# A change to a kernel

A Trainium2 kernel in raw Bass. Each change is traced through the code before it is run; then its result is given, and at the end why.

## The inputs

From the reference program:

~~~python
kernel_name = 'mk_adaln_d1_jaxref_r4_f4c4b8'
_drawn_inputs = setup_inputs
def setup_inputs(seed: int=0):
    np.random.seed(seed)
    _w = jnp.asarray
    def _L0_attn_setup():
        import jax, jax.numpy as jnp
        import numpy as np
        B, N, D_IN, D_OUT, H = (2, 512, 256, 256, 16)
        HEAD_DIM = D_OUT // H
        key = jax.random.key(seed)
        ks = jax.random.split(key, 8)
        s = 0.02
        return {'x': jax.random.normal(ks[0], (B, N, D_IN), dtype=jnp.float32), 'Wq': jax.random.normal(ks[1], (D_IN, D_OUT), dtype=jnp.float32) * s, 'Wk': jax.random.normal(ks[2], (D_IN, D_OUT), dtype=jnp.float32) * s, 'Wv': jax.random.normal(ks[3], (D_IN, D_OUT), dtype=jnp.float32) * s, 'Wo': jax.random.normal(ks[4], (D_OUT, D_OUT), dtype=jnp.float32) * s, 'bo': jnp.zeros((D_OUT,), dtype=jnp.float32), 'w': jax.random.uniform(ks[5], (H,), dtype=jnp.float32), 'v': jax.random.uniform(ks[6], (H,), dtype=jnp.float32)}
    _L0_attn_in = _L0_attn_setup()
    def _L0_ffn_setup():
        import jax, jax.numpy as jnp
        import numpy as np
        B, S, D = (4, 1024, 256)
        DD = 4 * D
        N_EXPERTS = 8
        CAPACITY = 1.0
        LN_EPS = 1e-05
        key = jax.random.key(seed)
        ks = jax.random.split(key, 8)
        s1 = 1.0 / np.sqrt(D)
        s2 = 1.0 / np.sqrt(DD)
        return {'x': jax.random.normal(ks[0], (B, S, D), jnp.float32), 'gate_w': jax.random.normal(ks[1], (N_EXPERTS, D), jnp.float32) * 0.02, 'ln_w': jnp.ones((D,), jnp.float32), 'ln_b': jnp.zeros((D,), jnp.float32), 'fc1s': jax.random.normal(ks[2], (N_EXPERTS, DD, D), jnp.float32) * s1, 'b1s': jax.random.normal(ks[3], (N_EXPERTS, DD), jnp.float32) * s1, 'fc2s': jax.random.normal(ks[4], (N_EXPERTS, D, DD), jnp.float32) * s2, 'b2s': jax.random.normal(ks[5], (N_EXPERTS, D), jnp.float32) * s2}
    _L0_ffn_in = _L0_ffn_setup()
    _L0_c = _w((lambda *s: np.random.randn(*s).astype(np.float32) * 0.05)(2, 256))
    _L0_wmod = _w((lambda *s: np.random.randn(*s).astype(np.float32) * 0.05)(256, 6 * 256) * 256 ** (-0.5))
    _d = {'L0_attn_x': _L0_attn_in['x'], 'L0_attn_Wq': _L0_attn_in['Wq'], 'L0_attn_Wk': _L0_attn_in['Wk'], 'L0_attn_Wv': _L0_attn_in['Wv'], 'L0_attn_Wo': _L0_attn_in['Wo'], 'L0_attn_bo': _L0_attn_in['bo'], 'L0_attn_w': _L0_attn_in['w'], 'L0_attn_v': _L0_attn_in['v'], 'L0_ffn_gate_w': _L0_ffn_in['gate_w'], 'L0_ffn_ln_w': _L0_ffn_in['ln_w'], 'L0_ffn_ln_b': _L0_ffn_in['ln_b'], 'L0_ffn_fc1s': _L0_ffn_in['fc1s'], 'L0_ffn_b1s': _L0_ffn_in['b1s'], 'L0_ffn_fc2s': _L0_ffn_in['fc2s'], 'L0_ffn_b2s': _L0_ffn_in['b2s'], 'L0_c': _L0_c, 'L0_wmod': _L0_wmod}
    _x0 = _d['L0_attn_x']
    _d['L0_attn_x'] = jax.random.normal(jax.random.fold_in(jax.random.key(seed), 1), (2, 2048, 256), dtype=_x0.dtype)
    del _x0
    return _d
def setup_inputs(seed=0):
    import zlib
    import numpy as np
    out = dict(_drawn_inputs(seed))
    spreads = {'L0_attn_bo': (0.0, 0.322), 'L0_ffn_ln_w': (1.0, 0.6), 'L0_ffn_ln_b': (0.0, 2.0)}
    factors = {'L0_attn_Wq': 8.0,
     'L0_attn_Wk': 8.0,
     'L0_attn_Wv': 8.0,
     'L0_attn_Wo': 8.0,
     'L0_attn_w': 8.0,
     'L0_attn_v': 8.0,
     'L0_ffn_b1s': 49.429,
     'L0_ffn_b2s': 64.0}
    for name, (base, spread) in spreads.items():
        noise = np.random.default_rng([zlib.crc32(name.encode()), seed]).standard_normal(out[name].shape)
        drawn = base * np.exp(spread * noise) if base else spread * noise
        out[name] = jnp.asarray(drawn.astype(out[name].dtype))
    for name, factor in factors.items():
        out[name] = (out[name] * factor).astype(out[name].dtype)
    return out
~~~

## The kernel

This version passes the check below. Parts that the changes do not touch are left out, as marked.

~~~python
from contextlib import ExitStack
import concourse.bass as bass
from concourse import mybir
F32 = mybir.dt.float32
BF16 = mybir.dt.bfloat16
I32 = mybir.dt.int32
U32 = mybir.dt.uint32
ALU = mybir.AluOpType
ACT = mybir.ActivationFunctionType
AX = mybir.AxisListType
P = 128
B, N, D = 2, 2048, 256
H = 16
HD = D // H
TOK = B * N
NT = TOK // P
BT = N // P
KC = D // P
E = 8
F = 4 * D
FC = F // P
CAP = TOK // E
EC = CAP // P
# ... lines 24 to 31 left out
C_ID, C_DIAG, C_FULL, C_SAME, C_BELOW, C_IOTA, C_TILE, C_ROW = (128 * i for i in range(8))
C_ROW = C_TILE + NT * E
C_W = C_ROW + NT * E
def adaln_block(nc, x, c_t, wmod, wq, wk, wv, wo, bo, dist_w, dist_v, gate_t, ln_w, ln_b,
                fc1_t, b1, fc2_t, b2, consts, out, debug=None):
    ctx = ExitStack()
    with ctx:
        def sb(name, shape, dt=F32):
            return ctx.enter_context(nc.sbuf_tensor(name, shape, dt))
        def ps(name, shape, dt=F32):
            return ctx.enter_context(nc.psum_tensor(name, shape, dt))
# ... lines 43 to 55 left out
        region_p = sb("region_p", [P, 2048])
# ... lines 57 to 64 left out
        same_expert = bconst[:, C_SAME:C_SAME + P]
        rows_before = bconst[:, C_BELOW:C_BELOW + P]
# ... lines 67 to 82 left out
        loaded = [ctx.enter_context(nc.semaphore("loaded0")), ctx.enter_context(nc.semaphore("loaded1"))]
# ... lines 84 to 94 left out
        with ExitStack() as st, nc.Block() as block:
            sem = lambda name: st.enter_context(nc.semaphore(name))
# ... lines 97 to 109 left out
            psum_xt = st.enter_context(nc.psum_tensor("psum_xt", [P, KC, GW], F32))
            psum_proj = st.enter_context(nc.psum_tensor("psum_proj", [P, PB, GW], F32))
            psum_rows = st.enter_context(nc.psum_tensor("psum_rows", [P, 2, D], F32))
            psum_val = st.enter_context(nc.psum_tensor("psum_val", [P, 2, 2, D], F32))
# ... lines 114 to 127 left out
            cs = st.enter_context(nc.sbuf_tensor("cs", [P, 4, KC, B], F32))
            dw_sb = st.enter_context(nc.sbuf_tensor("dw_sb", [P, 4], F32))
            bo_sb = st.enter_context(nc.sbuf_tensor("bo_sb", [P, D], F32))
            stats = st.enter_context(nc.sbuf_tensor("stats", [P, NT, 6], F32))
# ... lines 132 to 162 left out
            def _(pool):
                pool.dma_start(ident[:, :], consts[:, C_ID:C_ID + P]).then_inc(ld_ident, 16)
                for c in range(4):
                    if c:
                        pool.wait_ge(dist_iota, c)
                    nc.gpsimd.iota(dist[32 * c:32 * c + 32, :], [[-1, DQ]], base=N - 1 - c * DQ, channel_multiplier=0,
# ... lines 169 to 181 left out
                for u in range(4 * NG):
                    pool.wait_ge(part2, u + 1)
                    nc.gpsimd.tensor_tensor(parts[u % SPLITS][:, 2, :], rest[:, u % SPLITS, :], parts[u % SPLITS][:, 1, :],
                                            ALU.subtract).then_inc(part3, 1)
# ... lines 186 to 246 left out
            def _(dve):
                steps = [0]
                def step(ins):
                    steps[0] += 1
                    ins.then_inc(dve_step, 1)
                    dve.wait_ge(dve_step, steps[0])
                def silu():
# ... lines 254 to 256 left out
                    step(nc.vector.tensor_tensor(cs[:, 1, :, :], cs[:, 0, :, :], cs[:, 3, :, :], ALU.mult))
                    dve.sem_inc(silu_done, 1)
                    nc.vector.tensor_copy(silu_bc, cs[:, 1, :, :].unsqueeze(3).to_broadcast([P, KC, B, P])).then_inc(silu_done, 1)
                def distances():
                    dve.wait_ge(ld_dist, 32)
                    step(nc.vector.tensor_scalar(dw_sb[:, 3:4], dw_sb[:, 0:1], -1.0, None, ALU.mult))
# ... lines 263 to 274 left out
                def normed_tiles(g):
# ... lines 276 to 281 left out
                    for t in range(g * LN_GROUP, (g + 1) * LN_GROUP):
                        last = nc.vector.tensor_scalar(xn[:, t % 8, :], xs[:, t, :], moments[:, t, 0:1], rstd[:, t:t + 1],
                                                       ALU.subtract, ALU.mult)
                    last.then_inc(xn_done, 1)
                def transposed(g):
# ... lines 287 to 289 left out
                    nc.vector.tensor_scalar(ht[:, 1, g * GW:(g + 1) * GW], psum_xt[:, 1, :],
                                            modt[:, 3, g // (NG // B):g // (NG // B) + 1],
                                            modt[:, 1, g // (NG // B):g // (NG // B) + 1], ALU.mult, ALU.add).then_inc(ht1_done, 1)
                def remainder(u):
# ... lines 294 to 300 left out
                    nc.vector.tensor_tensor(a, b_, c_, ALU.subtract).then_inc(rest1, 1)
                def factors():
                    dve.wait_ge(dist_exp, 2)
                    step(nc.vector.tensor_scalar(dw_sb[:, 2:3], dw_sb[:, 2:3], 1.0, 1.0 / HD ** 0.5, ALU.add, ALU.mult))
                    step(nc.vector.tensor_scalar_add(dist, dist, 1.0))
                    step(nc.vector.reciprocal(dist, dist))
                    step(nc.vector.tensor_scalar(dist, dist, dw_sb[:, 2:3], None, ALU.mult))
                    nc.vector.memset(dist[96:P, N - 3 * DQ:DQ], 0.0).then_inc(dist_done, 1)
                def gate_rows(n):
# ... lines 310 to 312 left out
                    nc.vector.tensor_scalar(gtmp[:, 0, :], raw, 0.0, 2.0, ALU.is_ge, ALU.mult)
                    step(nc.vector.tensor_scalar(gtmp[:, 1, :], raw, -1.0, 0.25, ALU.mult, ALU.max))
# ... lines 315 to 320 left out
                    step(nc.vector.scalar_tensor_tensor(dst, gtmp[:, 0, :], -1.0, gtmp[:, 1, :], ALU.add, ALU.mult))
                    if i == 0:
                        dve.wait_ge(ld_rest, 16 * N_REST)
                        dve.wait_ge(ld_bo, 16)
                        for k in range(KC):
                            nc.vector.tensor_tensor(wo_gated[:, b, k, :], wo_sb[:, k, :], attn_gate[:, b, :], ALU.mult)
                        nc.vector.tensor_tensor(bo_gated[:, b, :], bo_sb[:, :], attn_gate[:, b, :], ALU.mult)
# ... lines 328 to 418 left out
def attention(nc, o):
    region_a, region_o, region_p = (o[k] for k in ("region_a", "region_o", "region_p"))
# ... lines 421 to 474 left out
    with ExitStack() as st, nc.Block() as block:
        sem = lambda name: st.enter_context(nc.semaphore(name))
# ... lines 477 to 484 left out
        score_ps = st.enter_context(nc.psum_tensor("score_ps", [P, SB, SW], F32))
        turn_ps = st.enter_context(nc.psum_tensor("turn_ps", [P, 2, 4 * P], F32))
        pv_ps = st.enter_context(nc.psum_tensor("pv_ps", [P, 2, 2 * P], F32))
        back_ps = st.enter_context(nc.psum_tensor("back_ps", [P, 4, P], F32))
        maxima = st.enter_context(nc.sbuf_tensor("maxima", [P, 5, NTL], F32))
        csum = st.enter_context(nc.sbuf_tensor("csum", [P, B, BT, HD + 1], F32))
        crec = st.enter_context(nc.sbuf_tensor("crec", [P, B, BT], F32))
# ... lines 492 to 660 left out
        def _(dve):
# ... lines 662 to 665 left out
            def scale(s, h):
# ... lines 667 to 688 left out
                nc.vector.tensor_tensor_reduce(out=row, in0=src, in1=factors[:, b, u0:u0 + (hi - lo) * P], scale=1.0,
                                               scalar=start, op0=ALU.mult, op1=ALU.max,
                                               accum_out=maxima[:, place, n:n + 1]).then_inc(scaled_x if act_s else scaled_y, 1)
            def shift(n, h):
# ... lines 693 to 696 left out
                nc.vector.tensor_scalar(row, row, 0.0, top(n), ALU.max, ALU.subtract).then_inc(shifted, 1)
            def emit(what, j, h):
# ... lines 699 to 703 left out
                elif what == "back":
                    b, c = j // 4, j % 4
                    dve.wait_ge(back_done, h * NC + (j + 1))
                    nc.vector.tensor_reduce(csum[:, b, 4 * c:4 * c + 4, :],
                                            back_ps[:, :, :].rearrange("p q (j r) -> p q r j", r=VW)[:, :, 0:HD + 1, :],
                                            AX.X, ALU.add).then_inc(summed, 1)
                else:
# ... lines 711 to 714 left out
                    ordered = [v.rearrange("p (m r w) d -> p r m w d", r=2, w=2)
                               for v in (csum[:, b, :, 0:HD], crec[:, b, :].unsqueeze(2).to_broadcast([P, BT, HD]))]
                    for r in range(2):
# ... lines 718 to 720 left out
                        nc.vector.tensor_tensor(dst, *parts, ALU.mult)
            over_heads(dve, emit, lead_in_tiles, tile_program)
        @block.gpsimd
        def _(pool):
            def emit(what, n, h):
# ... lines 726 to 730 left out
                if small(n):
                    wait_scaled(pool, n, h)
                    pool.sem_inc(passed_pool, 1)
                    row = rows[hi][:, lo * P:hi * P]
                    nc.gpsimd.tensor_scalar(row, row, 0.0, top(n), ALU.max, ALU.subtract).then_inc(shifted_small, 1)
                    pool.wait_ge(shifted_small, h * NSM + small_to[n])
                else:
                    pool.wait_ge(shifted, h * (NTL - NSM) + (n + 1 - small_to[n]))
                pool.sem_inc(passed_pool, 1)
                block = rows[hi][:, (hi - 1) * P:hi * P]
                nc.gpsimd.affine_select(out=block, in_=block, pattern=[[-1, P]], compare_op=ALU.is_ge, fill=MASKED,
                                        base=P - 1, channel_multiplier=-1).then_inc(masked, 1)
            def shift_x(n, lo, hi, h):
                wait_scaled(pool, n, h)
                pool.sem_inc(passed_pool, 1)
                nc.gpsimd.tensor_scalar(maxima[:, 4, n:n + 1], top(n), -1.0, 0.0, ALU.mult, ALU.add).then_inc(negated, 1)
                pool.wait_ge(negated, h * NXT + x_tiles_to[n])
                pool.sem_inc(passed_pool, 1)
                row = rows[hi][:, 0:lo * P]
                nc.gpsimd.tensor_scalar(row, row, maxima[:, 4, n:n + 1], 1.0, ALU.add, ALU.mult).then_inc(shifted_x, 1)
            over_heads(pool, emit, lead_in_tiles, tile_program)
def mixture(nc, o):
    g_ = lambda *names: [o[k] for k in names]
    x, out, normed, fc1_t, fc2_t, b2 = g_("x", "out", "normed", "fc1_t", "fc2_t", "b2")
    xs, context, ident, gates, gate_sb = g_("xs", "context", "ident", "gates", "gate_sb")
    wo_gated, bo_gated, lnw_sb, lnb_sb, b1_sb = g_("wo_gated", "bo_gated", "lnw_sb", "lnb_sb", "b1_sb")
    same_expert, rows_before, tile_of, row_of, iota_row = g_("same_expert", "rows_before", "tile_of", "row_of", "iota_row")
    region_a, region_v, region_s, region_t, region_o, region_p, region_x = g_(
        "region_a", "region_v", "region_s", "region_t", "region_o", "region_p", "region_x")
    GT = 4
    G = NT // GT
    GB = G // B
    T2 = NT // 2
# ... lines 764 to 770 stand in the diff
        xb_done, ctx_turned, ctxt_done, proj_done = sem("xb_done"), sem("ctx_turned"), sem("ctxt_done"), sem("proj_done")
        x2_done, rstd1_done, z_done, h2_done, rstd2_done = sem("x2_done"), sem("rstd1_done"), sem("z_done"), sem("h2_done"), sem("rstd2_done")
        h2_turned, h2t_done, gate_mm, gate_saved, gate_back, logits_done = (
            sem("h2_turned"), sem("h2t_done"), sem("gate_mm"), sem("gate_saved"), sem("gate_back"), sem("logits_done"))
        gbh_done, base_done, normed_done = sem("gbh_done"), sem("base_done"), sem("normed_done")
        st_out, st_normed, st_scores = sem("st_out"), sem("st_normed"), sem("st_scores")
        dve_step, cleared = sem("dve_step2"), sem("cleared2")
        centred, exped, scores_done, scores_turned = sem("centred"), sem("exped"), sem("scores_done"), sem("scores_turned")
        counted, totalled, places_done, places_turned = sem("counted"), sem("totalled"), sem("places_done"), sem("places_turned")
        onehot_done, tokens_mm, tokens_done, idx_moved = sem("onehot_done"), sem("tokens_mm"), sem("tokens_done"), sem("idx_moved")
        ld_weights, gathered = [sem("ld_weights0"), sem("ld_weights1")], [sem("gathered0"), sem("gathered1")]
        idx_copied, y_turned, yt_done = sem("idx_copied"), sem("y_turned"), sem("yt_done")
        fc1_mm, gelu_done, fc2_mm, o_done, scattered = sem("fc1_mm"), sem("gelu_done"), sem("fc2_mm"), sem("o_done"), sem("scattered")
        sum_done, kept_done, gw_step, bits_set = sem("sum_done"), sem("kept_done"), sem("gw_step"), sem("bits_set")
        var_done, sqrt_done = [sem("var1_done"), sem("var2_done")], [sem("sqrt1_done"), sem("sqrt2_done")]
        passed_pool = sem("passed_pool2")
        bank = [st.enter_context(nc.psum_tensor(f"bank{i}", [P, 512], F32)) for i in range(8)]
        ctx_ps, h2_ps, gate_ps, small_ps = bank[0:2], bank[2:4], bank[6], bank[7]
        proj_ps = [bank[4 + i][:, :].rearrange("p (t d) -> p t d", d=D) for i in range(2)]
        y_ps, fc1_ps, fc2_ps = bank[0:2], bank[2:4], bank[4:6]
        ctxt = region_s[:, 0:2048].rearrange("p (i k t) -> p i k t", i=2, k=KC)
        h2t = region_s[:, 2048:4096].rearrange("p (i k t) -> p i k t", i=2, k=KC)
        h2 = region_a[:, :].rearrange("p (t d) -> p t d", d=D)
        base = region_v[:, :].rearrange("p (t d) -> p t d", d=D)
        nrm = context
        stats = region_t[:, 0:NT * 6].rearrange("p (t s) -> p t s", s=6)
        mom = region_t[:, 192:192 + 2 * NT * 2].rearrange("p (l t s) -> p l t s", l=2, s=2)
        rst = region_t[:, 320:320 + 2 * NT].rearrange("p (l t) -> p l t", l=2)
        nmr = region_t[:, 384:384 + 2 * NT].rearrange("p (l t) -> p l t", l=2)
        gate_t_sb = region_t[:, 512:512 + 2 * P].rearrange("p (i t) -> p i t", i=2)
        scores = region_t[:, 1024:1024 + COLS].rearrange("p (h t e) -> p h t e", h=2, e=E)
        row_stat = region_t[:, 1280:1280 + 2 * NT].rearrange("p (i t) -> p i t", i=2)
# ... lines 803 to 811 stand in the diff
        place_i = region_p[:, 0:3 * COLS].bitcast(I32).rearrange("p (i c) -> p i c", i=3)
        high_hot = region_t[:, 2048:4096].bitcast(BF16).rearrange("p (r c) -> p r c", r=HIGH)
        low_hot = region_o[:, :].bitcast(BF16).rearrange("p (r c) -> p r c", r=LOW)
# ... lines 815 to 821 stand in the diff
        kept = st.enter_context(nc.sbuf_tensor("kept", [P, 2, B, EC], F32))
        w1_sb = [region_x[:, i * 4096:i * 4096 + 2048].rearrange("p (k f) -> p k f", k=KC) for i in range(2)]
        w2_sb = [region_x[:, i * 4096 + 2048:(i + 1) * 4096].rearrange("p (f d) -> p f d", d=D) for i in range(2)]
        hidden = region_a[:, 0:4096].rearrange("p (f t) -> p f t", f=FC)
        yt = region_a[:, 4096:6144].rearrange("p (i k t) -> p i k t", i=2, k=KC)
        o_sb = region_a[:, 6144:8192].rearrange("p (i c d) -> p i c d", i=2, c=EC)
# ... lines 828 to 833 stand in the diff
                emit(2 * n + 1, n, 1, True, True)
            emit(E - 2, E // 2 - 1, 0, True, False)
            emit(E - 1, E // 2 - 1, 1, False, False)
        def at(e, base=0):
            return bass.ds(e + base, 1) if not isinstance(e, int) else slice(e + base, e + base + 1)
        @block.sync
        def _(sp):
            XQ = NT // 4
            for i in range(4):
                sp.dma_start(xs[:, i * XQ:(i + 1) * XQ, :],
                             x[i * XQ * P:(i + 1) * XQ * P, :].rearrange("(t p) d -> p t d", p=P)).then_inc(ld_x[i], 16)
            for g in range(G):
                t0, t1 = g * GT, (g + 1) * GT
                sp.wait_ge(base_done, g + 1)
                sp.dma_start(out[t0 * P:t1 * P, :].rearrange("(t p) d -> p t d", p=P), base[:, t0:t1, :]).then_inc(st_out, 16)
                sp.wait_ge(normed_done, g + 1)
                sp.dma_start(normed[t0 * P:t1 * P, 0:D].rearrange("(t p) d -> p t d", p=P), nrm[:, t0:t1, :]).then_inc(st_normed, 16)
            def load(e, i):
                src = fc1_t[at(e), :, :]
                sp.dma_start(w1_sb[i], src.rearrange("o (k p) f -> p (o k) f", p=P)).then_inc(ld_weights[i], 16)
                src = fc2_t[at(e), :, :]
                sp.dma_start(w2_sb[i], src.rearrange("o (f p) d -> p (o f) d", p=P)).then_inc(ld_weights[i], 16)
                src = b2[at(e), :]
                sp.dma_start(b2_sb[:, i, :], bass.AP(tensor=src.tensor, offset=src.offset, ap=[[0, P], [1, D]])).then_inc(ld_weights[i], 16)
            sp.wait_ge(st_out, 16 * G)
            for i in range(2):
                load(i, i)
            sp.wait_ge(scores_done, 1)
            for half in range(2):
                sp.dma_start(normed[:, D:NW].rearrange("(t h p) e -> h p t e", h=2, p=P)[half], scores[:, half, :, :]).then_inc(st_scores, 16)
            sp.wait_ge(tokens_done, 1)
            for j in range(P // LOW):
                sp.dma_start(idx_all[j * LOW:(j + 1) * LOW, :, :], idx_low[:, :, j * EC:(j + 1) * EC]).then_inc(idx_moved, 16)
# ... lines 867 to 872 left out
        def _(pe):
            for s in range(G + 5):
# ... lines 875 to 889 left out
                        for k in range(KC):
                            last = nc.tensor.matmul(proj_ps[i // 2][:, i % 2, :], ctxt[:, g % 2, k, i * P:(i + 1) * P],
                                                    wo_gated[:, g // GB, k, :], start=(k == 0), stop=(k == KC - 1))
                    last.then_inc(proj_done, 1)
                if 0 <= s - 3 < G:
                    g = s - 3
                    pe.wait_ge(h2_done, g + 1)
                    for k in range(KC):
                        if g:
                            pe.wait_ge(h2t_done, KC * (g - 1) + k + 1)
                        for i in range(GT):
                            last = nc.tensor.transpose(h2_ps[k][:, i * P:(i + 1) * P], h2[:, g * GT + i, k * P:(k + 1) * P], ident[:, :])
                        last.then_inc(h2_turned, 1)
                if 0 <= s - 4 < G:
                    g = s - 4
                    pe.wait_ge(h2t_done, KC * (g + 1))
                    if g:
                        pe.wait_ge(gate_saved, g)
                    else:
                        pe.wait_ge(cleared, 1)
                    for k in range(KC):
                        for i in range(GT):
                            last = nc.tensor.matmul(gate_ps[32 * i:32 * i + E, 0:P], gate_sb[:, k, :],
                                                    h2t[:, g % 2, k, i * P:(i + 1) * P], start=(k == 0), stop=(k == KC - 1))
                    last.then_inc(gate_mm, 1)
                if 0 <= s - 5:
                    g = s - 5
                    pe.wait_ge(gate_saved, g + 1)
                    if g:
                        pe.wait_ge(logits_done, g)
                    nc.tensor.transpose(small_ps[:, 0:P], gate_t_sb[:, g % 2, :], ident[:, :]).then_inc(gate_back, 1)
            pe.wait_ge(scores_done, 1)
            for half in range(2):
# ... lines 923 to 934 stand in the diff
            last.then_inc(places_turned, 1)
            pe.wait_ge(onehot_done, 3)
            for e in range(E):
                for t in range(NT):
                    c = t * E + e
                    last = nc.tensor.matmul(bank[5][0:LOW, e * 2 * HIGH:(e + 1) * 2 * HIGH], low_hot[:, :, c],
                                            token_of[:, :, :, c], start=(t == 0), stop=(t == NT - 1))
                last.then_inc(tokens_mm, 1)
            def turn(n, i):
                pe.wait_ge(gathered[i], n * (16 * EC) + 16 * EC)
                for k in range(KC):
                    for c in range(EC):
                        last = nc.tensor.transpose(y_ps[k][:, c * P:(c + 1) * P], y_sb[:, i, c, k * P:(k + 1) * P], ident[:, :])
                    last.then_inc(y_turned, 1)
            def emit(e, n, i, ahead, gathers):
                pe.wait_ge(ld_weights[i], n * 48 + 48)
                pe.wait_ge(yt_done, e * KC + KC)
                for f in range(FC):
                    pe.wait_ge(gelu_done, e * FC + (f + 1))
                    for k in range(KC):
                        last = nc.tensor.matmul(fc1_ps[f % 2][:, :], w1_sb[i][:, k, f * P:(f + 1) * P], yt[:, i, k, :],
                                                start=(k == 0), stop=(k == KC - 1))
                    last.then_inc(fc1_mm, 1)
                if ahead:
                    turn(n + i, 1 - i)
                for c in range(EC):
                    pe.wait_ge(sum_done, e * EC + (c + 1))
                    for f in range(FC):
                        if c == 0 and f >= FC - 2:
                            pe.wait_ge(gelu_done, e * FC + (f + 3))
                        last = nc.tensor.matmul(fc2_ps[c % 2][:, 0:D], hidden[:, f, c * P:(c + 1) * P], w2_sb[i][:, f, :],
                                                start=(f == 0), stop=(f == FC - 1))
# ... lines 967 to 970 left out
        def _(act):
# ... lines 972 to 975 left out
            for s in range(G + 5):
# ... lines 977 to 993 left out
                if 0 <= s - 2 < G:
                    g = s - 2
                    act.wait_ge(rstd1_done, g + 1)
                    for t in range(g * GT, (g + 1) * GT):
                        last = nc.scalar.activation(h2[:, t, :], xs[:, t, :], ACT.Identity, bias=nmr[:, 0, t:t + 1], scale=rst[:, 0, t:t + 1])
                    last.then_inc(z_done, 1)
                if 0 <= s - 4 < G:
                    g = s - 4
                    act.wait_ge(gate_mm, g + 1)
                    if g >= 2:
                        act.wait_ge(gate_back, g - 1)
                    nc.scalar.copy(gate_t_sb[:, g % 2, :], gate_ps[:, 0:P]).then_inc(gate_saved, 1)
                if 0 <= s - 3 < G:
                    g = s - 3
                    act.wait_ge(rstd2_done, g + 1)
                    for t in range(g * GT, (g + 1) * GT):
                        last = nc.scalar.activation(nrm[:, t, :], h2[:, t, :], ACT.Identity, bias=nmr[:, 1, t:t + 1], scale=rst[:, 1, t:t + 1])
                    last.then_inc(normed_done, 1)
            act.wait_ge(centred, 1)
            nc.scalar.activation(scores[:, :, :, :], scores[:, :, :, :], ACT.Exp).then_inc(exped, 1)
            def emit(e, n, i, ahead, gathers):
                for f in range(FC):
                    act.wait_ge(fc1_mm, e * FC + (f + 1))
                    nc.scalar.activation(hidden[:, f, :], fc1_ps[f % 2][:, :], ACT.Gelu_apprx_tanh,
                                         bias=b1_sb[:, at(e), f].rearrange("p o -> p o")).then_inc(gelu_done, 1)
            over_experts(act, emit)
        @block.vector
        def _(dve):
            dve.sem_inc(sum_done, 2)
            steps = [0]
            def step(ins):
                steps[0] += 1
                ins.then_inc(dve_step, 1)
# ... lines 1027 to 1033 stand in the diff
                    last = nc.vector.bn_stats(stats[:, t, :], src[:, t, :])
                step(last)
                for t in range(t0, t1):
                    last = nc.vector.bn_aggr(mom[:, lvl, t, :], stats[:, t, :])
                step(last)
                nc.vector.tensor_scalar_add(rst[:, lvl, t0:t1], mom[:, lvl, t0:t1, 1], EPS).then_inc(var_done[lvl], 1)
            def rest_of_norm(lvl, g, done):
                t0, t1 = g * GT, (g + 1) * GT
                dve.wait_ge(sqrt_done[lvl], g + 1)
                step(nc.vector.reciprocal(rst[:, lvl, t0:t1], rst[:, lvl, t0:t1]))
                nc.vector.scalar_tensor_tensor(nmr[:, lvl, t0:t1], mom[:, lvl, t0:t1, 0], -1.0, rst[:, lvl, t0:t1], ALU.mult, ALU.mult).then_inc(done, 1)
            for s in range(G + 5):
                if 0 <= s - 2 < G:
                    rest_of_norm(0, s - 2, rstd1_done)
                if 0 <= s - 3 < G:
                    rest_of_norm(1, s - 3, rstd2_done)
                if 0 <= s - 1 < G:
                    g = s - 1
                    t0, t1 = g * GT, (g + 1) * GT
                    dve.wait_ge(proj_done, g + 1)
                    dve.wait_ge(xb_done, g + 1)
                    nc.vector.tensor_tensor(xs[:, t0:t0 + 2, :], xs[:, t0:t0 + 2, :], proj_ps[0], ALU.add)
                    nc.vector.tensor_tensor(xs[:, t0 + 2:t1, :], xs[:, t0 + 2:t1, :], proj_ps[1], ALU.add).then_inc(x2_done, 1)
                    dve.wait_ge(x2_done, g + 1)
                    norm(0, g, xs)
                if 0 <= s - 2 < G:
                    g = s - 2
                    b, t0, t1 = g // GB, g * GT, (g + 1) * GT
                    dve.wait_ge(z_done, g + 1)
                    step(nc.vector.tensor_tensor(h2[:, t0:t1, :], h2[:, t0:t1, :], gates[:, b, 1, :].unsqueeze(1).to_broadcast([P, GT, D]), ALU.mult))
                    nc.vector.tensor_tensor(h2[:, t0:t1, :], h2[:, t0:t1, :], gates[:, b, 0, :].unsqueeze(1).to_broadcast([P, GT, D]), ALU.add).then_inc(h2_done, 1)
                    dve.wait_ge(h2_done, g + 1)
                    norm(1, g, h2)
                if 0 <= s - 5:
                    g = s - 5
                    dve.wait_ge(gate_back, g + 1)
                    nc.vector.tensor_copy(scores[:, :, 2 * g:2 * g + 2, :].rearrange("p h t e -> p t h e"),
                                          small_ps[:, 0:P].rearrange("p (t h r) -> p t h r", t=2, h=2)[:, :, :, 0:E]).then_inc(logits_done, 1)
            dve.wait_ge(logits_done, G)
# ... lines 1073 to 1114 stand in the diff
            nc.vector.tensor_scalar(place_i[:, 1, :], place_i[:, 0, :], LOW.bit_length() - 1, None, ALU.arith_shift_right)
            step(nc.vector.tensor_scalar(place_i[:, 2, :], place_i[:, 0, :], LOW - 1, None, ALU.bitwise_and))
            nc.vector.tensor_copy(high, place_i[:, 1, :])
            step(nc.vector.tensor_scalar_add(low, place_i[:, 2, :], 1.0))
            for r in range(HIGH):
                last = nc.vector.tensor_scalar(high_hot[:, r, :], high, float(r + 1), None, ALU.is_equal)
            step(last)
            for i, part in enumerate((tile_of, row_of)):
                nc.vector.tensor_tensor(token_of[:, i, :, :], high_hot, part.unsqueeze(1).to_broadcast([P, HIGH, COLS]),
                                        ALU.mult).then_inc(onehot_done, 1)
            for r in range(LOW):
                last = nc.vector.tensor_scalar(low_hot[:, r, :], low, float(r + 1), None, ALU.is_equal)
            last.then_inc(onehot_done, 1)
            dve.wait_ge(tokens_mm, E)
            found_ps = bank[5][0:LOW, 0:E * 2 * HIGH].rearrange("p (e s r) -> p e s r", e=E, s=2)
            step(nc.vector.tensor_scalar(idx_f, found_ps[:, :, 0, :], float(P), None, ALU.mult))
            nc.vector.tensor_tensor(idx_low[:, :, :], idx_f, found_ps[:, :, 1, :], ALU.add).then_inc(tokens_done, 1)
            dve.wait_ge(idx_moved, 16 * (P // LOW))
            nc.vector.tensor_scalar(sides[:, 0, :, :], idx_all[:, :, :], float(N), None, ALU.is_lt)
            step(nc.vector.tensor_scalar(sides[:, 1, :, :], idx_all[:, :, :], float(N), None, ALU.is_ge))
            def normed_in(e, i):
                for k in range(KC):
                    dve.wait_ge(y_turned, e * KC + (k + 1))
                    nc.vector.tensor_scalar(yt[:, i, k, :], y_ps[k][:, :], lnw_sb[:, k:k + 1], lnb_sb[:, k:k + 1],
                                            ALU.mult, ALU.add).then_inc(yt_done, 1)
            def emit(e, n, i, ahead, gathers):
                dve.wait_ge(gathered[i], n * (16 * EC) + 16 * EC)
                for b in range(B):
                    last = nc.vector.tensor_tensor(kept[:, i, b, :], y_sb[:, i, :, at(e, D)].rearrange("p c o -> p (c o)"),
                                                   sides[:, b, at(e), :].rearrange("p o c -> p (o c)"), ALU.mult)
                last.then_inc(kept_done, 1)
                dve.wait_ge(kept_done, e + 1)
                for c in range(EC):
                    last = nc.vector.tensor_scalar(gw[:, c, :], gates[:, 0, 2, :], kept[:, i, 0, c:c + 1], None, ALU.mult)
                last.then_inc(gw_step, 1)
                dve.wait_ge(gw_step, e * 2 + 1)
                for c in range(EC):
                    last = nc.vector.scalar_tensor_tensor(gw[:, c, :], gates[:, 1, 2, :], kept[:, i, 1, c:c + 1], gw[:, c, :], ALU.mult, ALU.add)
                last.then_inc(gw_step, 1)
                if ahead:
                    normed_in(e + 1, 1 - i)
                for c in range(EC):
                    dve.wait_ge(fc2_mm, e * EC + (c + 1))
                    if c == 0:
                        dve.wait_ge(ld_weights[i], n * 48 + 48)
                    nc.vector.tensor_tensor(o_sb[:, i, c, :], fc2_ps[c % 2][:, 0:D], b2_sb[:, i, :], ALU.add).then_inc(sum_done, 1)
                    dve.wait_ge(sum_done, e * EC + (c + 3))
                    if c == 0:
                        dve.wait_ge(gw_step, e * 2 + 2)
                    nc.vector.tensor_tensor(o_sb[:, i, c, :], o_sb[:, i, c, :], gw[:, c, :], ALU.mult).then_inc(o_done, 1)
            normed_in(0, 0)
# ... lines 1166 to 1173 stand in the diff
                    t0, t1 = g * GT, (g + 1) * GT
                    if g % 2 == 0:
                        pool.wait_ge(ld_x[g // 2], 16)
                    nc.gpsimd.tensor_tensor(xs[:, t0:t1, :], xs[:, t0:t1, :], bo_gated[:, g // GB, :].unsqueeze(1).to_broadcast([P, GT, D]),
                                            ALU.add).then_inc(xb_done, 1)
                if s >= 3:
                    g = s - 3
                    t0, t1 = g * GT, (g + 1) * GT
                    pool.wait_ge(h2_done, g + 1)
                    nc.gpsimd.tensor_tensor(base[:, t0:t1, :], h2[:, t0:t1, :], gates[:, g // GB, 2, :].unsqueeze(1).to_broadcast([P, GT, D]),
                                            ALU.mult).then_inc(gbh_done, 1)
                    pool.wait_ge(gbh_done, g + 1)
                    nc.gpsimd.tensor_tensor(base[:, t0:t1, :], base[:, t0:t1, :], xs[:, t0:t1, :], ALU.add).then_inc(base_done, 1)
            def gather(e, i):
                nc.gpsimd.tensor_copy(idx_cur[:, i, :], idx_all[:, at(e), :].rearrange("p o c -> p (o c)")).then_inc(idx_copied, 1)
                pool.wait_ge(idx_copied, e + 1)
                pool.sem_inc(passed_pool, 1)
                for c in range(EC):
                    nc.gpsimd.indirect_dma_start(y_sb[:, i, c, :], None, normed,
                                                 bass.IndirectOffsetOnAxis(ap=idx_cur[:, i, c:c + 1], axis=0)).then_inc(gathered[i], 16)
            def emit(e, n, i, ahead, gathers):
                for c in range(EC):
                    pool.wait_ge(o_done, e * EC + (c + 1))
                    pool.sem_inc(passed_pool, 1)
                    nc.gpsimd.indirect_dma_start(out, bass.IndirectOffsetOnAxis(ap=idx_cur[:, i, c:c + 1], axis=0),
                                                 o_sb[:, i, c, :], None, compute_op=ALU.add).then_inc(scattered, 16)
                pool.wait_ge(scattered, e * (16 * EC) + 16 * EC)
                pool.sem_inc(passed_pool, 1)
                if gathers:
                    gather(e + 2, i)
            pool.wait_ge(idx_moved, 16 * (P // LOW))
            pool.wait_ge(st_normed, 16 * G)
            pool.wait_ge(st_scores, 32)
# ... lines 1207 to 1210 left out
def kernel(L0_attn_x, L0_attn_Wq, L0_attn_Wk, L0_attn_Wv, L0_attn_Wo, L0_attn_bo, L0_attn_w, L0_attn_v,
# ... lines 1212 to 1226 left out
    col = np.arange(NT * E)
    consts[:, C_TILE:C_TILE + NT * E] = (2 * (col // E % (NT // 2)) + col // (NT * E // 2))[None, :]
# ... lines 1229 to 1253 left out
~~~

## The check

Each version is built for the chip and then run in the instruction-level simulator with its race detector on. The run must end, and the outputs must be finite and agree with the reference within bounds. A version can fail by a data race, a semaphore race, a deadlock, NaN or inf, wrong values, a read of memory that it has not written, or a refusal by the build. The simulator fills memory that was never written with NaN and refuses most reads of bytes that still belong to an earlier tile.

## Change 1, to the kernel above

~~~diff
--- before.py
+++ after.py
@@ -764,7 +764,8 @@
     COLS = NT * E
     LOW = 32
     HIGH = CAP // LOW
-    BITS = 30
+    DIGITS = 15
+    TRIES = 3
     with ExitStack() as st, nc.Block() as block:
         sem = lambda name: st.enter_context(nc.semaphore(name))
         ld_x = [sem(f"ld_x2_{i}") for i in range(4)]
@@ -803,9 +804,11 @@
         def tokens(i):
             return region_p[:, i * 256:(i + 1) * 256]
         scores_t, above, equal, chosen, run, zeros, trash = (tokens(i) for i in range(7))
-        found = st.enter_context(nc.sbuf_tensor("found", [P, 4], I32))
-        bits = st.enter_context(nc.sbuf_tensor("bits", [P, BITS], I32))
-        count_b = st.enter_context(nc.sbuf_tensor("count_b", [P, 4], BF16))
+        found = st.enter_context(nc.sbuf_tensor("found", [P, 2 + 2 * TRIES], I32))
+        threshold, digit_found = found[:, 0:1], found[:, 1:2]
+        candidates, next_ones = found[:, 2:2 + TRIES], found[:, 2 + TRIES:2 + 2 * TRIES]
+        bits = st.enter_context(nc.sbuf_tensor("bits", [P, DIGITS, TRIES], I32))
+        count_b = st.enter_context(nc.sbuf_tensor("count_b", [P, 2 * TRIES + 4], BF16))
         count_f = st.enter_context(nc.sbuf_tensor("count_f", [P, 4], F32))
         high = region_t[:, 1536:1536 + COLS // 2].bitcast(BF16)
         low = region_t[:, 1664:1664 + COLS // 2].bitcast(BF16)
@@ -815,7 +818,7 @@
         token_of = region_s[:, :].bitcast(BF16).rearrange("p (s r c) -> p s r c", r=HIGH, s=2)
         idx_low = st.enter_context(nc.sbuf_tensor("idx_low", [LOW, E, HIGH], U32))
         idx_f = region_t[0:LOW, 1792:1792 + E * HIGH].rearrange("p (e r) -> p e r", e=E)
-        powers = st.enter_context(nc.sbuf_tensor("powers", [P, BITS], I32))
+        powers = st.enter_context(nc.sbuf_tensor("powers", [P, DIGITS, TRIES], I32))
         idx_all = st.enter_context(nc.sbuf_tensor("idx_all", [P, E, EC], U32))
         idx_cur = st.enter_context(nc.sbuf_tensor("idx_cur", [P, 2, EC], U32))
         sides = st.enter_context(nc.sbuf_tensor("sides", [P, B, E, EC], F32))
@@ -828,6 +831,9 @@
         y_sb = region_v[:, 0:2 * EC * NW].rearrange("p (i c w) -> p i c w", i=2, c=EC)
         b2_sb = region_v[:, 4096:4096 + 2 * D].rearrange("p (i d) -> p i d", i=2)
         gw = region_v[:, 5120:5120 + EC * D].rearrange("p (c d) -> p c d", c=EC)
+        ABOVE, EQUAL, CHOSEN = (2 * TRIES + m for m in range(3))
+        def tries(i):
+            return slice(i % 2 * TRIES, (i % 2 + 1) * TRIES)
         def over_experts(eng, emit):
             with eng.Fori(0, E // 2 - 1) as n:
                 emit(2 * n, n, 0, True, True)
@@ -923,12 +929,14 @@
                 last = nc.tensor.transpose(small_ps[:, half * P:(half + 1) * P],
                                            scores[:, half, :, :].rearrange("p t e -> p (t e)"), ident[:, :])
             last.then_inc(scores_turned, 1)
-            for i in range(BITS + 1):
+            for i in range(DIGITS + 1):
                 pe.wait_ge(counted, i + 1)
-                nc.tensor.matmul(gate_ps[:, i % 2:i % 2 + 1], same_expert, count_b[:, i % 2:i % 2 + 1], start=True, stop=True).then_inc(totalled, 1)
+                cols = tries(i) if i < DIGITS else slice(ABOVE, ABOVE + 1)
+                nc.tensor.matmul(gate_ps[:, cols], same_expert, count_b[:, cols], start=True, stop=True).then_inc(totalled, 1)
             for i in range(2):
-                pe.wait_ge(counted, BITS + 2 + i)
-                nc.tensor.matmul(gate_ps[:, 2 + i:3 + i], rows_before, count_b[:, 2 + i:3 + i], start=True, stop=True).then_inc(totalled, 1)
+                pe.wait_ge(counted, DIGITS + 2 + i)
+                col = (EQUAL, CHOSEN)[i]
+                nc.tensor.matmul(gate_ps[:, col:col + 1], rows_before, count_b[:, col:col + 1], start=True, stop=True).then_inc(totalled, 1)
             pe.wait_ge(places_done, 1)
             for half in range(2):
                 last = nc.tensor.transpose(small_ps[:, half * P:(half + 1) * P], chosen[:, half * P:(half + 1) * P], ident[:, :])
@@ -1027,7 +1035,7 @@
                 dve.wait_ge(dve_step, steps[0])
             nc.vector.memset(gate_ps[:, :], 0.0).then_inc(cleared, 1)
             dve.wait_ge(bits_set, 2)
-            nc.vector.tensor_tensor(bits[:, :], bits[:, :], powers[:, :], ALU.logical_shift_left)
+            nc.vector.tensor_tensor(bits[:, :, :], bits[:, :, :], powers[:, :, :], ALU.logical_shift_left)
             def norm(lvl, g, src):
                 t0, t1 = g * GT, (g + 1) * GT
                 for t in range(t0, t1):
@@ -1073,42 +1081,47 @@
             every = scores[:, :, :, :].rearrange("p h t e -> p (h t) e")
             step(nc.vector.tensor_reduce(row_stat[:, 0, :], every, AX.X, ALU.max))
             nc.vector.tensor_tensor(every, every, row_stat[:, 0, :].unsqueeze(2).to_broadcast([P, NT, E]), ALU.subtract).then_inc(centred, 1)
-            nc.vector.memset(found[:, 0:1], 0)
+            nc.vector.memset(threshold, 0)
             nc.vector.memset(zeros, 0.0)
             dve.wait_ge(exped, 1)
             step(nc.vector.tensor_reduce(row_stat[:, 0, :], every, AX.X, ALU.add))
             step(nc.vector.reciprocal(row_stat[:, 1, :], row_stat[:, 0, :]))
             nc.vector.tensor_tensor(every, every, row_stat[:, 1, :].unsqueeze(2).to_broadcast([P, NT, E]), ALU.mult).then_inc(scores_done, 1)
-            step(nc.vector.tensor_copy(found[:, 1:2], bits[:, BITS - 1:BITS]))
+            step(nc.vector.tensor_copy(candidates, bits[:, DIGITS - 1, :]))
             dve.wait_ge(scores_turned, 1)
             step(nc.vector.tensor_copy(scores_t, small_ps[:, 0:2 * P]))
-            for i in range(BITS):
-                bit = BITS - 1 - i
-                nc.vector.tensor_scalar(trash, scores_t, found[:, 1:2].bitcast(F32), None, ALU.is_ge, ALU.add,
-                                        accum_out=count_b[:, i % 2:i % 2 + 1]).then_inc(counted, 1)
+            for i in range(DIGITS):
+                digit = DIGITS - 1 - i
+                for c in range(TRIES):
+                    at_c = tries(i).start + c
+                    last = nc.vector.tensor_scalar(trash, scores_t, candidates[:, c:c + 1].bitcast(F32), None, ALU.is_ge, ALU.add,
+                                                   accum_out=count_b[:, at_c:at_c + 1])
+                last.then_inc(counted, 1)
                 if i:
-                    step(nc.vector.tensor_tensor(found[:, 0:1], found[:, 0:1], found[:, 2:3], ALU.bitwise_or))
-                if bit:
-                    nc.vector.tensor_tensor(found[:, 3:4], found[:, 0:1], bits[:, bit - 1:bit], ALU.bitwise_or)
+                    step(nc.vector.tensor_tensor(threshold, threshold, digit_found, ALU.bitwise_or))
+                if digit:
+                    nc.vector.tensor_tensor(next_ones, bits[:, digit - 1, :], threshold.to_broadcast([P, TRIES]), ALU.bitwise_or)
                 dve.wait_ge(totalled, i + 1)
-                step(nc.vector.tensor_scalar(found[:, 2:3], gate_ps[:, i % 2:i % 2 + 1], float(CAP), float(1 << bit), ALU.is_ge, ALU.mult))
-                if bit:
-                    step(nc.vector.tensor_tensor(found[:, 1:2], found[:, 3:4], found[:, 2:3], ALU.bitwise_or))
-            step(nc.vector.tensor_tensor(found[:, 0:1], found[:, 0:1], found[:, 2:3], ALU.bitwise_or))
-            threshold = found[:, 0:1].bitcast(F32)
-            nc.vector.tensor_scalar(above, scores_t, threshold, None, ALU.is_gt, ALU.add, accum_out=count_b[:, BITS % 2:BITS % 2 + 1]).then_inc(counted, 1)
-            nc.vector.tensor_scalar(equal, scores_t, threshold, None, ALU.is_equal, ALU.add, accum_out=count_b[:, 2:3]).then_inc(counted, 1)
-            dve.wait_ge(counted, BITS + 2)
+                step(nc.vector.tensor_scalar(count_f[:, 0:TRIES], gate_ps[:, tries(i)], float(CAP), None, ALU.is_ge, ALU.add,
+                                             accum_out=count_f[:, TRIES:TRIES + 1]))
+                step(nc.vector.tensor_scalar(digit_found, count_f[:, TRIES:TRIES + 1], float(1 << 2 * digit), None, ALU.mult))
+                if digit:
+                    step(nc.vector.tensor_tensor(candidates, next_ones, digit_found.to_broadcast([P, TRIES]), ALU.bitwise_or))
+            step(nc.vector.tensor_tensor(threshold, threshold, digit_found, ALU.bitwise_or))
+            threshold_f = threshold.bitcast(F32)
+            nc.vector.tensor_scalar(above, scores_t, threshold_f, None, ALU.is_gt, ALU.add, accum_out=count_b[:, ABOVE:ABOVE + 1]).then_inc(counted, 1)
+            nc.vector.tensor_scalar(equal, scores_t, threshold_f, None, ALU.is_equal, ALU.add, accum_out=count_b[:, EQUAL:EQUAL + 1]).then_inc(counted, 1)
+            dve.wait_ge(counted, DIGITS + 2)
             step(nc.vector.tensor_tensor_scan(run, equal, zeros, 0.0, ALU.add, ALU.add))
-            dve.wait_ge(totalled, BITS + 2)
-            step(nc.vector.tensor_scalar(count_f[:, 0:1], gate_ps[:, BITS % 2:BITS % 2 + 1], -1.0, float(CAP), ALU.mult, ALU.add))
-            step(nc.vector.tensor_tensor(count_f[:, 0:1], count_f[:, 0:1], gate_ps[:, 2:3], ALU.subtract))
+            dve.wait_ge(totalled, DIGITS + 2)
+            step(nc.vector.tensor_scalar(count_f[:, 0:1], gate_ps[:, ABOVE:ABOVE + 1], -1.0, float(CAP), ALU.mult, ALU.add))
+            step(nc.vector.tensor_tensor(count_f[:, 0:1], count_f[:, 0:1], gate_ps[:, EQUAL:EQUAL + 1], ALU.subtract))
             step(nc.vector.scalar_tensor_tensor(equal, run, count_f[:, 0:1], equal, ALU.is_le, ALU.mult))
             step(nc.vector.tensor_tensor(above, above, equal, ALU.add))
-            nc.vector.tensor_scalar(trash, above, 1.0, None, ALU.mult, ALU.add, accum_out=count_b[:, 3:4]).then_inc(counted, 1)
+            nc.vector.tensor_scalar(trash, above, 1.0, None, ALU.mult, ALU.add, accum_out=count_b[:, CHOSEN:CHOSEN + 1]).then_inc(counted, 1)
             step(nc.vector.tensor_tensor_scan(run, above, zeros, 0.0, ALU.add, ALU.add))
-            dve.wait_ge(totalled, BITS + 3)
-            step(nc.vector.tensor_copy(count_f[:, 1:2], gate_ps[:, 3:4]))
+            dve.wait_ge(totalled, DIGITS + 3)
+            step(nc.vector.tensor_copy(count_f[:, 1:2], gate_ps[:, CHOSEN:CHOSEN + 1]))
             nc.vector.scalar_tensor_tensor(chosen, run, count_f[:, 1:2], above, ALU.add, ALU.mult).then_inc(places_done, 1)
             dve.wait_ge(places_turned, 1)
             step(nc.vector.tensor_scalar(place_i[:, 0, :], small_ps[:, 0:2 * P], float(LOW - 1), None, ALU.add))
@@ -1166,8 +1179,8 @@
             over_experts(dve, emit)
         @block.gpsimd
         def _(pool):
-            nc.gpsimd.memset(bits[:, :], 1).then_inc(bits_set, 1)
-            nc.gpsimd.iota(powers[:, :], [[1, BITS]], base=0, channel_multiplier=0).then_inc(bits_set, 1)
+            nc.gpsimd.iota(bits[:, :, :], [[0, DIGITS], [1, TRIES]], base=1, channel_multiplier=0).then_inc(bits_set, 1)
+            nc.gpsimd.iota(powers[:, :, :], [[2, DIGITS], [0, TRIES]], base=0, channel_multiplier=0).then_inc(bits_set, 1)
             for s in range(G + 3):
                 if s < G:
                     g = s
~~~

### Trace

1. Hunks in order.
 - Constants: `BITS = 30` becomes `DIGITS = 15`, `TRIES = 3`.
 - Buffers: `found` is 8 int32 wide with views `threshold` (0), `digit_found` (1), `candidates` (2:5), `next_ones` (5:8). `bits` and `powers` become [P, 15, 3]. `count_b` is 10 bf16 wide. `count_f` stays 4 wide.
 - Columns: `ABOVE, EQUAL, CHOSEN` = 6, 7, 8. `tries(i)` is 0:3 or 3:6.
 - PE: 15 three-column matmuls, then one column at 6, then columns 7 and 8 of `gate_ps` (bank 6). Semaphores `counted` and `totalled`.
 - DVE: the shift takes 3-D operands, and the search loop counts three candidates per trip.
 - Pool: the `bits` memset becomes an iota, and the `powers` iota takes step 2.

2. Table contents. `iota(bits, [[0, DIGITS], [1, TRIES]], base=1)` gives 1, 2, 3 in every digit row, and `powers` gives 0, 2, ..., 28 repeated three times. Each iota increments `bits_set`, and DVE waits for 2 before the shift. Row 0 becomes 1, 2, 3, row 7 becomes c<<14, and row 14 becomes 0x10000000, 0x20000000, 0x30000000. The Trainium skill says that logical shifts run on raw bits, so these are exact. The shift carries no increment, but many `step` waits on later DVE instructions precede the first read of `bits`.

3. Does the copy into `candidates` lose bits through fp32? Row 14 holds 1, 2 and 3 times 2^28, each exact in fp32. `float(1 << 2 * digit)` parses as 1 << (2·digit), so `digit_found` is at most 3·2^28 = 805306368, exact and below 2^31. The OR instructions use raw bits. Closed.

4. Search by hand. Trip 0 has digit 14 and threshold 0. Counts go to `count_b[:, 0:3]`, and PE sums them into `gate_ps[:, 0:3]`. The candidates ascend, so the totals do not rise; the number of totals at least CAP = 512 is the largest digit that still keeps 512 scores. `count_f[:, 0:3]` takes the flags and `count_f[:, 3:4]` their sum, filling the width of 4 exactly. Then `digit_found` = sum·2^28, and `next_ones` = row 13 | 0, computed before. `candidates` = `next_ones` | `digit_found`.
 Trip 1 ORs the digit into `threshold` with a `step`, then forms `next_ones` from row 12 | `threshold`, and later adds digit 13. Trip 7 has digit 7, uses columns 3:6, and prepares row 6. Trip 14 has digit 0, uses columns 0:3, and skips both `if digit` lines; the OR after the loop adds the last digit. All 30 bits are covered, as before. Softmax scores reach at most 1.0 = 0x3F800000, and the highest candidate 0x3FFFFFFF is finite, so no NaN pattern arises.

5. Count precision. Each partition of `scores_t` holds 256 values, so a count is at most 256, an integer that bf16 holds exactly. PE sums the counts over partitions in fp32. The total is exact, and the comparison with 512 is sound. The new fp32 accumulator `count_f[:, 3:4]` sums at most 3. It uses the form `is_ge, ALU.add, accum_out=` with a PSUM input and SBUF outputs; VectorE may read one PSUM tensor.

6. Semaphore counts. DVE increments `counted` once per trip on the third instruction: 15 in all. `above` gives 16, `equal` 17, and the `trash` count for `CHOSEN` 18. PE waits i + 1 for i = 0..15, then 17 and 18. `totalled` reaches 15 by the last trip, then 16, 17, 18. DVE waits i + 1, then DIGITS + 2 = 17, then 18. Every wait has its producer ahead of it, so no cycle appears.

7. Are the first two `accum_out` writes complete when PE sees `counted`? Only the third carries the increment. The Trainium skill states that VectorE's queue is strict FIFO and that the next operation does not start until the pipe empties, apart from stale reads of a preceding result. Is this coverage enough? The third instruction is later in the same FIFO and its completion is what PE waits for; the other `last.then_inc` groups, such as the `high_hot` loop with `step(last)`, rest on that too. The writes go to distinct elements of `count_b`, and none of the three reads another's output.

8. The three counts all write `trash` with no wait between them. Is that a race? Formerly each count was followed by `step` waits before the next `trash` write; now there are two adjacent write-after-write pairs per trip. `trash` is tokens(6), columns 1536:1792 of `region_p`, and nothing reads it. The Trainium skill warns of unsynchronised same-engine read-after-write on DVE, not of ordered writes; its drain account has the next operation start after the pipe has emptied. The hardware value is therefore harmless. Whether the detector treats an in-order write pair as unordered is not settled by a printed line; this remains the residual risk.

9. Read-after-write inside a trip. `next_ones` is written without an increment. Two `step` waits, on the flag count and on `digit_found`, follow it before `candidates` reads it, so a later completion in the FIFO covers it. `threshold` is a `step` before `next_ones` reads it. `count_f[:, 3:4]` is a `step` before the scalar multiply reads it. `candidates` is a `step` before the next counts. `digit_found` is read by the OR of trip i under `step` before its rewrite. The rewrite of `candidates` follows the `totalled` wait, so the counts reading it have ended. All closed.

10. Reuse of `count_b` and PSUM. Trip i + 2 rewrites the columns of trip i after DVE has waited `totalled` ≥ i + 1. PE's matmul i + 1 writes bank 6 only after counts that follow the DVE `step` reading the totals of trip i, so the engines do not meet in the bank. At the end, `ABOVE` and `EQUAL` are read after `totalled` ≥ 17. PE's last matmul needs `counted` = 18, issued after those reads completed under `step`. Does `start=True` for column 7 destroy column 6? The skill says only bits are cleared, not data. Every group here is a single matmul, so nothing is lost. Closed.

11. Operands. The matmul pairs bf16 `same_expert` with a bf16 moving slice at byte offset 0, 6 or 12, a multiple of 2 as element alignment requires. Output `gate_ps[:, cols]` is fp32 in one bank, 3 columns. `threshold.to_broadcast([P, TRIES])` takes a [P, 1] view to step 0 in the free dimension. `candidates[:, c:c + 1].bitcast(F32)` keeps 4 bytes per element. `threshold_f` is used in both final comparisons. Iota on Pool writes int32 in SBUF; its zero step repeats a value.

12. First writers. `threshold` has its memset, `candidates` the copy from row 14, `next_ones` trip 0, and `digit_found` trip 0 before the `if i` read. Columns 6, 7 and 8 of `count_b` and `gate_ps` are each written before use. `count_f[:, 0:2]` is rewritten for the final use after the loop. SBUF growth is 60 + 60 + 16 + 12 = 148 bytes per partition, small.

13. Weighing. The radix-4 search gives the same threshold, the semaphore counts agree, and the operands are legal. The riskiest new access is the adjacent unsynchronised writes of `trash`. It closes by VectorE's in-order queue and by `last.then_inc(counted, 1)` standing on the third instruction, with no reader of `trash`. The smaller doubt is a detector strict about same-engine write pairs, which would give a data race. The forecast is a pass.

Verdict before the run: it passes the check (chance of passing: 87 in 100).

### Result

The version failed with a data race.

~~~text
RaceCondition: Single-core race (core 0)
WRITE(region_p) without proper synchronization with prior op WRITE(region_p) which is DVE instruction #3580, but this WRITE is only synchronized with DVE instructions through #3579.
Prior Instruction I-8355 : DVE TensorScalarPtr wait:S[dve_step2]>=61 out=[dt.float32@region_p_set+1536:[[2048, 128], [1, 256]], dt.bfloat16@count_b_set:[[10, 128], [1, 1]]] in=[dt.float32@region_p_set:[[2048, 128], [1, 256]], dt.float32@found_set+2:[[8, 128], [1, 1]]] op0=AluOpType.is_ge reverse0=False op1=AluOpType.add reverse1=False apply_transpose=False is_tensor_scalar_addr=False is_scalar_tensor_tensor=False is_tensor_tensor_scan=False negate_second_output=False 
Current Instruction I-8356 : DVE TensorScalarPtr out=[dt.float32@region_p_set+1536:[[2048, 128], [1, 256]], dt.bfloat16@count_b_set+1:[[10, 128], [1, 1]]] in=[dt.float32@region_p_set:[[2048, 128], [1, 256]], dt.float32@found_set+3:[[8, 128], [1, 1]]] op0=AluOpType.is_ge reverse0=False op1=AluOpType.add reverse1=False apply_transpose=False is_tensor_scalar_addr=False is_scalar_tensor_tensor=False is_tensor_tensor_scan=False negate_second_output=False 
~~~

## Trying a fix

Step 8 found this fault but wrongly dismissed it. Prior I-8355 (c = 0, `found_set+2`) and current I-8356 (c = 1, `found_set+3`) both write `trash`, `region_p_set+1536`; the order reaches only #3579, not #3580. Each repeated write needs a completed wait, supplied here by `step`.

~~~diff
--- before.py
+++ after.py
@@ -1097,4 +1097,6 @@
                     last = nc.vector.tensor_scalar(trash, scores_t, candidates[:, c:c + 1].bitcast(F32), None, ALU.is_ge, ALU.add,
                                                    accum_out=count_b[:, at_c:at_c + 1])
+                    if c < TRIES - 1:
+                        step(last)
                 last.then_inc(counted, 1)
                 if i:
~~~

Each of the first two counts now completes before the next writes `trash`, while the third keeps the single `counted` increment and is followed by existing `step` waits. The additional 30 `dve_step` increments match their waits through `steps[0]`, and `counted` still ends at 18. No buffer grows. A second fault hidden in the three-wide operands remains possible, but the later reads and rewrites all have covering waits, so a pass is likely. Chance of passing: 90 in 100.

The patched version passed the check.

The run confirms that `step` after the first two counts closes the race and that no second fault stops the check; the patched version was not run on a chip. The patch puts a completed wait between the writes that the message names. It changes no computed value, so what it mends is the order that the check demands of a scratch destination. "wrongly dismissed it" is too strong: step 8 called the detector's view "the residual risk", and step 13 then forecast a pass.

## Why change 1 failed

The rule, from the message, is that two writes of the same bytes need a synchronisation even on one VectorE queue. The kernel before the change kept it: one count per trip, with `step` waits before the next. Only the checker objects: no printed line reads `trash`, and each count's real result goes to its own `count_b` column, so the order of the overlapping writes cannot change a value.

The trace in hindsight. Step 8 reached the exact pair: "The three counts all write `trash` with no wait between them". It even noted that `step` waits had separated these writes before the change. It then argued from harmlessness on the chip, and left the detector's view as a residual risk. Step 13 forecast a pass on "VectorE's in-order queue", although the check fails on races whether or not a value suffers.

The printed kernel shows the convention. `dve.wait_ge(sum_done, e * EC + (c + 3))` stands between two adjacent VectorE writes of `o_sb[:, i, c, :]`, and `dve.wait_ge(gw_step, e * 2 + 1)` between two of `gw`. In both pairs the later instruction also reads the bytes, so these waits serve a read as well and do not isolate the rule for writes alone. The unwaited loops over `high_hot`, `low_hot` and `stats` write a different slice each time. Step 7 likened the new loop to the `high_hot` loop without noting that difference.

Steps 7 and 8 also took from the Trainium skill's VectorE page that the next operation starts after the pipe empties. That page adds that a next op that is not held starts earlier. Step 11 listed byte offsets 0, 6 and 12 for the moving slices and left out 14 and 16, where `EQUAL` and `CHOSEN` start; both are multiples of 2, so its conclusion stands.

To carry over. When one VectorE instruction is turned into a run of several with a single increment at the end, check every output of each one, a scratch destination included, for bytes shared with any earlier one of the run. The detector wants a wait or an explicit drain that covers the earlier write's completion before the later write, even if nothing reads the bytes.
